# A change to a kernel

A Trainium2 kernel in raw Bass. Each change is traced through the code before it is run; then its result is given, and at the end why.

## The inputs

The reference program's inputs, by name, type and shape:

~~~text
x: float32 [64, 128, 256]
ctx_1024: float32 [64, 128, 256]
L0_xattn_Wq: float32 [256, 16]
L0_xattn_bq: float32 [16]
L0_xattn_Wout: float32 [256, 256]
L0_xattn_bout: float32 [256]
L0_ffn_w_gate: float32 [704, 256]
L0_ffn_w_up: float32 [704, 256]
L0_ffn_w_down: float32 [256, 704]
~~~

## The kernel

This version passes the check below. Parts that the changes do not touch are left out, as marked.

~~~python
import math
from contextlib import ExitStack
import concourse.bass as bass
from concourse import mybir
ALU = mybir.AluOpType
ACT = mybir.ActivationFunctionType
AX = mybir.AxisListType
F32 = mybir.dt.float32
F16 = mybir.dt.float16
BF16 = mybir.dt.bfloat16
U16 = mybir.dt.uint16
U32 = mybir.dt.uint32
P = 128
B, L, D = 64, 128, 256
DH = 16
HEADS = D // DH
FF = 704
K_TOP = 12
BLK = 16
NBX = D // BLK
NBH = FF // BLK
ROWS8 = L // HEADS
LN_EPS = 1e-5
KC = D // P
# ... lines 25 to 40 left out
QT = 4
NQ = B // QT
AHEAD = 4
SLOT = P // QT
GU_CH = 2 * FF // P
SEGS = [(256 * c, 256 * min(2, GU_CH - c)) for c in range(0, GU_CH, 2)] + [(256 * GU_CH + FF * j, FF) for j in range(2)]
WCOLS = 256 * GU_CH + 2 * FF
N_GU = len(SEGS) - 2
W_FIRST = 2
NP = B // 2
IH = BLK // 2
RUN_H, RUN_X = 2 * NBH, 2 * NBX
K_H, K_HQ, K_XQ, K_W, K_R = 3, 3, 4, 4, 3
NS = 2 * (NBH + NBX)
SC0 = -2
# ... lines 56 to 60 left out
def need(eng, sem, count):
    if not isinstance(count, int) or count > 0:
        eng.wait_ge(sem, count)
def high_half(ap):
    return ap.bitcast(U16).rearrange("p (n two) -> p n two", two=2)[:, :, 1]
def build(nc, x, ctx, wq, bq, wout, bout, w_gate, w_up, w_down, out):
    es = ExitStack()
    with es:
# ... lines 69 to 76 left out
        ident = sb("ident", [P, P])
        ident16 = sb("ident16", [P, P], F16)
        ones = sb("ones", [P, P])
# ... lines 80 to 89 left out
        w_raw = sb("w_raw", [P, WCOLS])
# ... lines 91 to 96 left out
        w_inv = sb("w_inv", [P, 2])
        w_fac = sb("w_fac", [P, 2])
        inv_gu = sb("inv_gu", [P, 1])
        inv_out = sb("inv_out", [P, 1])
        h_in = sb("h_in", [P, 1])
        out_fac = sb("out_fac", [P, 1])
        tiny = sb("tiny", [P, NS])
        root = sb("root", [P, 1])
        h_tmp = sb("h_tmp", [P, 2])
# ... lines 106 to 110 left out
        ident_out = sb("ident_out", [P, P])
# ... lines 112 to 120 left out
        top = sb("top", [P, 2, 8])
# ... lines 122 to 137 left out
        sl = sb("sl", [P, 2, 2 * NS], F16)
        hb = sb("hb", [P, 2 * FF])
        y_h = sb("y_h", [P, 2 * FF])
# ... lines 141 to 145 left out
        attn = w_raw[:, 2 * FF:2 * FF + 4 * DA].rearrange("p (a t n) -> p a t n", a=2, t=2)
        xn = w_q[0][:, :].bitcast(F32)[:, 0:4 * D].rearrange("p (a n) -> p a n", a=2)
        y_x = w_raw[:, 2 * FF + 4 * DA + 2 * D:2 * FF + 4 * DA + 4 * D]
        a_xTf = a_xT[:, :, :, :].rearrange("p a c n -> p (a c n)")
        pick = w_raw[:, 0:4 * P].rearrange("p (j l) -> p j l", j=4)
# ... lines 151 to 156 stand in the diff
        hq = ctx16[:, 0:8 * FF].rearrange("p (a t n) -> p a t n", a=2, t=2)
        xq = ctx16[:, 8 * FF:8 * FF + 8 * D].rearrange("p (a t w n) -> p a t w n", a=2, t=2, w=2)
# ... lines 159 to 163 left out
        ps = es.enter_context(nc.psum_tensor("ps", [P, 8, 512], F32))
        def bank(k):
            return ps[:, k, :]
        def bank16(k):
            return ps[:, k, :].bitcast(F16).rearrange("p (c n) -> p c n", n=P)
        s = {n: sem(n) for n in (
            "w_loaded", "d_loaded", "c_steps", "small_loaded", "late_loaded", "x_loaded0", "x_loaded1", "x_loaded2", "x_loaded3",
            "c_loaded0", "c_loaded1", "c_loaded2", "c_loaded3", "attn_loaded0", "attn_loaded1",
            "stored0", "stored1", "stored2", "stored3", "consts", "w_steps", "w_pool", "w_spread", "w_lo", "w_hi", "w_split", "root_set", "w_tr", "w_ev",
# ... lines 173 to 179 stand in the diff
        stored = [s["stored0"], s["stored1"], s["stored2"], s["stored3"]]
        a_io = [s["a_io0"], s["a_io1"], s["a_io2"], s["a_io3"]]
# ... lines 182 to 201 left out
        def turn(i):
            k = i - W_FIRST
            return k // 2 if k >= 0 and k % 2 == 0 and k // 2 < N_GU else None
# ... lines 205 to 208 left out
        def finish_at(g):
            return seg_at(g) + (2 if g == N_GU else 1)
        def tile_of(w, t):
            return w.rearrange("p (ih t r) -> p t ih r", ih=IH, t=2)[:, t]
        def pair_ok(n):
            return 0 <= n < NP
        def tile_ok(i):
            return 0 <= i < B
# ... lines 217 to 221 left out
        FILLS = []
        for part in range(2):
            for kc in range(KC):
                FILLS.append(("gu", part, kc, 0))
                FILLS.append(("gu", part, kc, 1))
        for part in range(2):
# ... lines 228 to 234 stand in the diff
                eng.wait_ge(s["w_tr"], f + 1)
                src = bank16(f % 4 if f < GU_FILLS else 6 + f % 2)
                if kind == "gu":
                    last = eng.activation(guT[part][:, a, b * FF:(b + 1) * FF].rearrange("p (ih c il) -> p c ih il", ih=IH, il=2),
                                          src.rearrange("p c n -> p (c n)")[:, b * (FF % P):b * (FF % P) + FF].rearrange(
                                              "p (c ih il) -> p c ih il", ih=IH, il=2), ACT.Copy)
                else:
                    flat = src.rearrange("p c n -> p (c n)")
                    whole = b - 1 if part == 1 and a + b == LOCH else b
                    dst = (dT_hi if part == 0 else dT_lo)[:, a:a + b, :].rearrange("p c n -> p (c n)")
                    if whole < b:
                        eng.activation(dst[0:HALF, whole * D:b * D], flat[0:HALF, whole * D:b * D], ACT.Copy)
                    last = eng.activation(dst[:, 0:whole * D], flat[:, 0:whole * D], ACT.Copy)
                last.then_inc(s["w_ev"], 1)
        block = es.enter_context(nc.Block())
        @block.sync
        def _(sp):
# ... lines 252 to 256 left out
            def load_c(i):
                if i >= AHEAD:
                    sp.wait_ge(s["trc"], 2 * (i - AHEAD + 1))
# ... lines 260 to 264 left out
            sp.wait_ge(s["consts"], 2)
            sp.dma_start(wq_sb[:, :, 0:DH], wq.rearrange("(c p) n -> p c n", p=P)).then_inc(s["small_loaded"], 16)
            for t in range(QT):
                sp.dma_start(bq_col[SLOT * t:SLOT * t + DH, :], bq.rearrange("(n a) -> n a", a=1)).then_inc(s["small_loaded"], 16)
            load_c(1)
            half, whole = FF - FF // P * P, FF // P
            for m, w in enumerate((w_gate, w_up)):
                c0, r0 = m * (whole + 1), m * half
                sp.dma_start(w_raw[:, c0 * D:(c0 + whole) * D].rearrange("p (c n) -> p c n", n=D),
                             w[r0:r0 + whole * P].rearrange("(c p) n -> p c n", p=P)).then_inc(s["w_loaded"], 16)
# ... lines 275 to 284 stand in the diff
            sp.wait_ge(s["g_ev"], 1)
            sp.dma_start(g_dram.rearrange("p (a n) -> p a n", a=2), g2[:, :].unsqueeze(1).broadcast_to([P, 2, P])).then_inc(s["g_io"], 16)
            sp.wait_ge(s["g_io"], 16)
            sp.dma_start(dg[:, :], bass.AP(g_dram.tensor, 0, [[2 * P + 1, P], [1, P]])).then_inc(s["g_io"], 16)
            sp.wait_ge(s["t_steps"], 7)
            sp.dma_start(w_dram.rearrange("p (a n) -> p a n", a=2), w2[:, :].unsqueeze(1).broadcast_to([P, 2, P])).then_inc(s["t_io"], 16)
            sp.wait_ge(s["t_io"], 16)
            sp.dma_start(cT[:, :], bass.AP(w_dram.tensor, P, [[2 * P - 1, P], [1, P]])).then_inc(s["t_io"], 16)
            def load_attn(n):
                if n >= 4:
                    sp.wait_ge(s["x1_done"], n - 1)
                if n == 2 or n % (NP // 4) == 0:
                    sp.wait_ge(a_io[n // (NP // 4)], 16)
                for t in range(2):
                    row = (2 * n + t) * ROWS8 * DA
                    sp.dma_start(attn[:, n % 2, t, :], bass.AP(a_dram.tensor, row, [[0, HEADS], [DA, ROWS8], [1, DA]])
                                 ).then_inc(attn_loaded[n % 2], 16)
            def turn_h(i):
# ... lines 303 to 309 stand in the diff
            def turn_x(n):
                sp.wait_ge(s["x4_steps"], K_XQ * (n + 1))
                need(sp, s["gu_done"], 2 * (n - 1))
                sp.dma_start_transpose(xqT[:, n % 2, :, :], xq[:, n % 2].rearrange("p t w n -> p (t w n)")).then_inc(xT[n % 2], 16)
            def store(i):
                sp.wait_ge(s["o_done"], i + 1)
                sp.dma_start(out[i], of[:, i % 4, :]).then_inc(stored[i % 4], 16)
            def store_attn(g):
                sp.wait_ge(s["t_steps"], 12 + g)
                sp.dma_start(a_dram[P * g:P * (g + 1), :], a_sb[:, g, :]).then_inc(a_io[g], 16)
# ... lines 320 to 324 left out
            load_attn(3)
            for st in range(FIRST, END):
# ... lines 327 to 340 stand in the diff
            for p in range(4):
                sp.wait_ge(stored[p], 4 * B)
        @block.gpsimd
        def _(pool):
            pool.memset(wq_sb[:], 0.0).then_inc(s["consts"], 1)
            pool.memset(bq_col[:], 0.0).then_inc(s["consts"], 1)
            pool.memset(ident[:], 0.0).then_inc(s["consts"], 1)
            pool.memset(ones[:], 1.0).then_inc(s["consts"], 1)
# ... lines 349 to 353 left out
            pool.affine_select(out=ident[:], in_=ident[:], compare_op=ALU.not_equal, fill=1.0, base=0,
                               pattern=[[-1, P]], channel_multiplier=1).then_inc(s["consts"], 1)
            pool.wait_ge(s["consts"], 6)
# ... lines 357 to 362 stand in the diff
                p = i % 2
                pool.wait_ge(s["stats"], 2 * (i + 1))
                need(pool, s["proj"], i - 1)
                nm = neg_mean[:, QT * i:QT * (i + 1)]
                pool.tensor_tensor(nm, a_mv[:, p, :, 0], neg_one[:, :], ALU.mult)
# ... lines 368 to 370 left out
            rstd_a(0)
            rstd_a(1)
# ... lines 373 to 390 stand in the diff
                                   sh[:, 0, cols].rearrange(two, two=2), ALU.subtract).then_inc(s["z_sl"], 1)
            def low_h(j):
                pool.wait_ge(s["h4_steps"], K_HQ * (j + 1))
                pool.wait_ge(s["sl"], j + 1 - SC0 + 1)
                for t in range(2):
                    need(pool, hT[2 * (j % 2) + t], 16 * (j // 2))
                for t in range(2):
                    pool.tensor_tensor(
                        hq[:, j % 2, t, FF:2 * FF].rearrange("p (ih r) -> p ih r", ih=IH),
                        h_g.bitcast(F16).rearrange("p (ih t r) -> p t ih r", ih=IH, t=2)[:, t],
                        sl[:, (j + 1) % 2, t * RUN_H:(t + 1) * RUN_H].unsqueeze(1).broadcast_to([P, IH, RUN_H]),
                        ALU.mult).then_inc(s["loh"], 1)
            def low_scales(st):
                if scaled(st):
# ... lines 405 to 410 left out
                    need(pool, s["loh"], 2 * (st - 2))
                    two = "p (b two) -> p b two"
                    pool.tensor_tensor(sl[:, st % 2, 2 * n0:2 * n1].rearrange(two, two=2),
                                       bm[:, 1, n0:n1].unsqueeze(2).broadcast_to([P, n1 - n0, 2]),
                                       sh[:, st % 2, 2 * n0:2 * n1].rearrange(two, two=2), ALU.subtract).then_inc(s["sl"], 1)
# ... lines 416 to 422 stand in the diff
                if st == NP:
                    for t in range(2):
# ... lines 425 to 428 left out
                if pair_ok(n):
                    pool.wait_ge(s["sq_done"], n + 1)
                    need(pool, s["xn_ready"], n - 1)
                    pool.tensor_scalar(s_ve[:, n % 2], s_sq[:, n % 2], 1.0 / D, LN_EPS, ALU.mult, ALU.add).then_inc(s["pool_st"], 1)
# ... lines 433 to 435 left out
                    pool.tensor_tensor(s_nmr[:, n % 2], s_nm[:, n % 2], s_r[:, n % 2], ALU.mult).then_inc(s["pool_st"], 1)
# ... lines 437 to 439 left out
                if pair_ok(n) and n >= 2:
                    pool.wait_ge(attn_loaded[n % 2], 32 * (n // 2))
                    if n == 2:
                        pool.wait_ge(s["x1_done"], 2)
                    need(pool, s["yx_done"], n - 2)
                    need(pool, s["pool_st"], K_R * (n - 1))
                    x1 = xs[:, 2 * n:2 * n + 2, :]
# ... lines 447 to 454 stand in the diff
                act.wait_ge(s["w_steps"], finish_at(g) + 3)
                act.activation(chunks_of(w_q[0], g), runs_of(g), ACT.Copy).then_inc(s["w_hi"], 1)
            def split(t, c, y, done, at, unit):
                top = high_half(y).bitcast(BF16)
                act.activation(c.bitcast(BF16), top, ACT.Square, scale=ANCHOR_SLOPE * unit).then_inc(done, 1)
                act.activation(t.bitcast(F16), top, ACT.Copy, scale=STICKY * unit).then_inc(done, 1)
                act.wait_ge(done, at + 1)
                act.activation(c.bitcast(BF16), c.bitcast(BF16), ACT.Square, bias=root[:, 0:1]).then_inc(done, 1)
            def w_split(g):
                n = SEGS[g][1]
                act.wait_ge(s["w_steps"], scaled_at(g))
                if g == 0:
                    act.wait_ge(s["root_set"], 1)
                split(scratch(h_t, g), scratch(h_c, g), scratch(y_h, g), s["w_split"], 3 * g, 1.0)
            def evac_x(i, u):
                act.wait_ge(s["trx"], 2 * i + u + 1)
# ... lines 471 to 478 left out
            def keep_v(g):
                act.wait_ge(s["v_tr"], QT * (g + 1))
                n = QT * QT
                act.activation(v_all[:, n * DH * g:n * DH * (g + 1)].rearrange("p (t d) -> p t d", d=DH),
                               bank(6).rearrange("p (t d) -> p t d", t=n)[:, :, 0:DH], ACT.Copy).then_inc(s["v_ev"], 1)
            for i in range(NQ):
# ... lines 485 to 489 left out
                if turn(i) is not None:
                    w_split(turn(i))
                if turn(i - 2) is not None:
                    w_hi(turn(i - 2))
            act.wait_ge(s["g_done"], NQ)
            act.activation(g_bias[:, :], bank(7)[:, P:P + 1], ACT.Copy).then_inc(s["g_col"], 1)
# ... lines 496 to 507 stand in the diff
                act.activation(sil[:, i % 2, :], gu_out(i)[:, 0:FF], ACT.Silu, scale=inv_gu[:, 0:1]).then_inc(s["sil_done"], 1)
            def residual(i):
                act.wait_ge(s["d_done"], i + 1)
                need(act, stored[i % 4], 16 * (i // 4))
                act.activation(of[:, i % 4, :], bank(6 + i % 2)[:, 0:D], ACT.Copy, scale=inv_out[:, 0:1]).then_inc(s["o_done"], 1)
            def last_split(t):
                cols, two = slice(t * RUN_H, (t + 1) * RUN_H), "p (b two) -> p b two"
                act.wait_ge(s["z_scale"], 2 * t + 1)
                act.wait_ge(s["h4_steps"], K_HQ * (NP - 2))
# ... lines 517 to 523 stand in the diff
                act.wait_ge(s["z_split"], 3 * t + 1)
                act.activation(c.bitcast(BF16), c.bitcast(BF16), ACT.Square, bias=root[:, 0:1]).then_inc(s["z_split"], 1)
            def normalise_x(e):
                if pair_ok(e):
                    act.wait_ge(s["pool_st"], K_R * (e + 1))
                    need(act, s["yx_done"], e - 1)
                    for t in range(2):
                        last = act.activation(xn[:, e % 2, t * D:(t + 1) * D], xs[:, 2 * e + t, :], ACT.Identity,
                                              scale=s_r[:, e % 2, t:t + 1], bias=s_nmr[:, e % 2, t:t + 1])
                    last.then_inc(s["xn_ready"], 1)
            def square_x(b):
                if pair_ok(b):
                    act.wait_ge(s["x1_done"], b + 1)
                    need(act, s["pool_st"], K_R * (b - 2) + 1)
                    need(act, s["sq_done"], b)
                    for t in range(2):
                        last = act.activation(sq_out[:, t, :], xs[:, 2 * b + t, :], ACT.Square, bias=s_nm[:, b % 2, t:t + 1],
                                              accum_out=s_sq[:, b % 2, t:t + 1])
                    last.then_inc(s["sq_done"], 1)
            def scale_high(st):
                if scaled(st):
                    n0, n1 = scaled(st)
                    act.wait_ge(s["sc_steps"], 2 * (st - SC0) + 1)
                    need(act, s["sl"], st - SC0 - 1)
                    need(act, s["h4_steps"], K_HQ * (st - 2))
                    need(act, s["x4_steps"], K_XQ * min(st + 1, NP))
                    act.activation(sh[:, st % 2, 2 * n0:2 * n1].rearrange("p (b two) -> p b two", two=2),
                                   bm[:, 1, n0:n1].unsqueeze(2).broadcast_to([P, n1 - n0, 2]), ACT.Copy
                                   ).then_inc(s["sh_done"], 1)
            def split_x(n):
                if pair_ok(n):
                    act.wait_ge(s["yx_done"], n + 1)
                    need(act, s["x4_steps"], K_XQ * n)
                    split(x_t[:, :], x_c[:, :], y_x, s["x_split"], 3 * n, X_SCALE)
            def split_h(j):
                act.wait_ge(s["yh_done"], j + 1)
                need(act, s["h4_steps"], K_HQ * (j - 1) + 2)
                split(h_t[:, :], h_c[:, :], y_h[:, :], s["h_split"], 3 * j, X_SCALE)
            def residuals(i):
                if tile_ok(i):
# ... lines 564 to 602 stand in the diff
        def _(pe):
            pe.wait_ge(s["consts"], 7)
            def turn_c(i, u):
# ... lines 606 to 612 left out
                last.then_inc(s["trc"], 1)
# ... lines 614 to 637 left out
            def spread_largest(part, dst):
                pe.wait_ge(s["w_steps"], 2 + part * (seg_at(N_GU - 1) + K_W))
                pe.matmul(dst, w_max[:, part:part + 1].broadcast_to([P, P]), ident[:, :], start=True, stop=True
                          ).then_inc(s["w_spread"], 1)
            def correlate(i):
# ... lines 643 to 650 left out
                pe.transpose(bank(6)[:, P * (i % QT):P * (i % QT + 1)], kT[:, i % 2, :], ident[:, :]).then_inc(s["v_tr"], 1)
            for i in range(NQ):
# ... lines 653 to 662 left out
                if i == W_FIRST:
                    spread_largest(0, bank(7)[:, 0:P])
                if i >= 1:
                    project(i - 1)
                if i >= 2:
# ... lines 668 to 673 stand in the diff
            pe.wait_ge(s["evc"], 2 * NQ)
            def transpose_weights(f):
                kind, part, a, b = FILLS[f]
                need(pe, s["w_ev"], f - 3 if f < GU_FILLS else f - 1)
                dst = bank16(f % 4 if f < GU_FILLS else 6 + f % 2)
# ... lines 679 to 697 left out
                                                    w_q[part][:, o + col:o + col + m], ident16[:, :])
# ... lines 699 to 706 stand in the diff
            for f in range(EARLY, GU_FILLS):
                transpose_weights(f)
            for _ in range(8):
                pe.matmul(bank(6)[:, 0:P], ones[:, :], ident[:, :], start=True, stop=True)
# ... lines 711 to 713 left out
            for h in range(2):
                pe.matmul(bank(5 + 2 * h)[:, 0:DA], cT[:, :], wout_sb[:, h, :], start=True, stop=True).then_inc(s["t_pe"], 1)
            pe.wait_ge(s["v_ev"], NQ // QT)
            pe.wait_ge(s["w_ev"], GU_FILLS)
            v_rows = v_all[:, :].rearrange("p (n two) -> p n two", two=2)
            for g in range(4):
# ... lines 720 to 725 left out
                if g == 1:
                    pe.wait_ge(s["t_steps"], 12)
                    pe.wait_ge(s["pick_set"], 2)
                    for j in range(4):
                        pe.matmul(bank(PICK_BANK[j])[:, 0:DA], pick[:, j, :], a_sb[:, 0, :], start=True, stop=True).then_inc(s["picked"], 1)
# ... lines 731 to 739 left out
            def down(j):
# ... lines 741 to 746 left out
                        pe.matmul(dst, hqT[:, j % 4, c, :], dT_lo[:, c, :], start=False, stop=False)
# ... lines 748 to 756 stand in the diff
                gu_bank(i, 0)
                gu_bank(i, 1).then_inc(s["gate_done"], 1)
                gu_bank(i, 2).then_inc(s["gu_done"], 1)
            for n in range(NP + 4):
                if tile_ok(2 * n - 7):
# ... lines 762 to 775 stand in the diff
                    down(2 * n - 6)
        @block.vector
        def _(dve):
            ws, n_gu = s["w_steps"], 256 * GU_CH // BLK
# ... lines 780 to 785 left out
            def w_segment(g):
                o, n = SEGS[g]
                nb, b0 = n // BLK, o // BLK
                at = seg_at(g)
                shape = [P, IH, nb, 2]
                runs = "p (ih b il) -> p ih b il"
                y = scratch(y_h, g)
                need(dve, s["w_split"], 3 * min(g, N_GU))
                dve.tensor_tensor(y.rearrange(runs, ih=IH, il=2),
                                  w_raw[:, o:o + n].rearrange("p (b ih il) -> p ih b il", ih=IH, il=2),
                                  w_rs[:, b0:b0 + nb].unsqueeze(1).unsqueeze(3).broadcast_to(shape), ALU.mult).then_inc(ws, 1)
                if g in (0, N_GU):
                    cols, part = cols_of(g)
                    dve.wait_ge(ws, at + 1)
                    dve.tensor_scalar(w_s[:, cols], w_s[:, cols], w_fac[:, part:part + 1], DOWN, ALU.mult, ALU.mult)
            def w_finish(g):
# ... lines 802 to 835 left out
                dve.tensor_tensor(qT[:, i % 2, 0:P], out[:, 0:P], qT[:, i % 2, 0:P], ALU.mult).then_inc(s["qk_ev"], 1)
            def w_prepare(part):
                cols = cols_of(part * N_GU)[0]
                at = part * (seg_at(N_GU - 1) + K_W)
                dve.wait_ge(s["d_loaded"] if part else s["w_loaded"], 16 if part else 16 * N_PIECES)
                dve.tensor_reduce(w_bm[:, cols], w_raw[:, BLK * cols.start:BLK * cols.stop].rearrange("p (b i) -> p b i", i=BLK),
                                  AX.X, ALU.max, apply_absolute_value=True).then_inc(ws, 1)
                dve.wait_ge(ws, at + 1)
                dve.tensor_reduce(w_max[:, part:part + 1], w_bm[:, cols], AX.X, ALU.max).then_inc(ws, 1)
                dve.tensor_scalar(w_s[:, cols], w_bm[:, cols], SIXTH, TINY, ALU.mult, ALU.max).then_inc(ws, 1)
                dve.wait_ge(ws, at + 3)
                dve.reciprocal(w_rs[:, cols], w_s[:, cols]).then_inc(ws, 1)
            def w_largest(part, src):
                dve.wait_ge(s["w_spread"], part + 1)
                dve.tensor_reduce(w_pow[:, part:part + 1], src, AX.X, ALU.max).then_inc(s["w_pool"], 1)
            def w_scales(part):
                one = slice(part, part + 1)
                at = part * (seg_at(N_GU - 1) + K_W)
                dve.wait_ge(s["w_pool"], part + 1)
                dve.tensor_scalar(w_pow[:, one].bitcast(U32), w_pow[:, one].bitcast(U32), 0x7F800000, None, ALU.bitwise_and
                                  ).then_inc(ws, 1)
                dve.wait_ge(ws, at + 5)
                dve.tensor_scalar(w_inv[:, one], w_pow[:, one], 2.0 ** -50, 2.0 ** -13, ALU.max, ALU.mult).then_inc(ws, 1)
                dve.wait_ge(ws, at + 6)
                dve.reciprocal(w_fac[:, one], w_inv[:, one]).then_inc(ws, 1)
# ... lines 861 to 872 left out
            for i in range(NQ):
                if i + 2 < NQ:
                    stats_a(i + 2)
                if i == 0:
# ... lines 877 to 882 stand in the diff
                    w_finish(turn(i - 1))
# ... lines 884 to 889 stand in the diff
            dve.tensor_scalar(h_tmp[:, 1:2], w_inv[:, 0:1], w_inv[:, 0:1], 2.0 ** (5 + 26), ALU.mult, ALU.mult).then_inc(cs, 1)
            dve.wait_ge(cs, 2)
            dve.memset(tiny[:, :], TINY * X_SCALE)
            dve.tensor_scalar(h_in[:, 0:1], h_tmp[:, 0:1], inv_gu[:, 0:1], DOWN / X_SCALE, ALU.mult, ALU.mult).then_inc(cs, 1)
            dve.wait_ge(cs, 3)
# ... lines 895 to 902 stand in the diff
            dve.wait_ge(s["m_sums"], 1)
            dve.tensor_scalar(wout_sb[:, :, D], m_sum[:, 0:2], -1.0 / D, None, ALU.mult)
            dve.tensor_scalar(bout_bc[:, D:DA], m_sum[:, 2:3], -1.0 / D, None, ALU.mult).then_inc(s["m_sums"], 1)
# ... lines 906 to 908 left out
            dve.tensor_scalar(corr[:, 0, 0:P], bank(4)[:, 0:P], 1.0 / (B * DH), None, ALU.mult).then_inc(ts, 1)
            dve.memset(corr[:, 1, P:P + 4], big)
            dve.wait_ge(ts, 1)
            dve.max(top[:, 0, :], corr[:, 0, 0:P]).then_inc(ts, 1)
            dve.wait_ge(ts, 2)
            dve.tensor_scalar(nmx[:, :], top[:, 0, 0:1], -1.0, None, ALU.mult).then_inc(ts, 1)
            dve.match_replace(corr[:, 1, 0:P], top[:, 0, :], corr[:, 0, 0:P], -big).then_inc(ts, 1)
            dve.wait_ge(ts, 4)
            dve.max(top[:, 1, :], corr[:, 1, :]).then_inc(ts, 1)
            dve.wait_ge(ts, 5)
            dve.match_replace(corr[:, 2, :], top[:, 1, :], corr[:, 1, :], -big).then_inc(ts, 1)
            dve.wait_ge(s["t_exp"], 1)
            dve.wait_ge(ts, 6)
            dve.scalar_tensor_tensor(out=w2[:, :], in0=corr[:, 2, 0:P], scalar=-big, in1=wexp[:, :],
                                     op0=ALU.is_equal, op1=ALU.mult).then_inc(ts, 1)
            dve.wait_ge(ts, 7)
# ... lines 925 to 939 stand in the diff
                dve.tensor_scalar(wp[:, h, :], bank(5 + 2 * h)[:, 0:DA], tsum[:, 1:2], None, ALU.mult).then_inc(ts, 1)
            for g in range(4):
                dve.wait_ge(s["t_pe"], 4 + g)
                dve.tensor_tensor(a_sb[:, g, :], bank(A_BANK[g])[:, 0:DA], bout_bc[:, :], ALU.add).then_inc(ts, 1)
                if g < 2:
                    first, step = PICK_BANK[2 * g], PICK_BANK[2 * g + 1] - PICK_BANK[2 * g]
                    part = ps[:, first:first + step + 1:step, 0:DA]
                    dve.wait_ge(s["picked"], 2 * g + 2)
# ... lines 948 to 953 stand in the diff
                dve.wait_ge(s["sil_done"], i + 1)
                dve.wait_ge(s["gu_done"], i + 1)
                if i >= 2:
                    dve.wait_ge(s["yh_done"], i // 2)
# ... lines 958 to 962 left out
            def times_runs(dst, q, scale, n):
                return dve.tensor_tensor(dst.rearrange("p t (ih r) -> p ih t r", ih=IH),
                                         q.bitcast(F16).rearrange("p (ih t r) -> p ih t r", ih=IH, t=2),
                                         scale.rearrange("p (t r) -> p t r", t=2).unsqueeze(1).broadcast_to([P, IH, 2, n]), ALU.mult)
            def last_scale(t):
                cols = slice(t * NBH, (t + 1) * NBH)
                dve.wait_ge(hs, K_H * (NP - 1) + 1 + t)
                dve.wait_ge(sc, 2 * (NP - SC0))
                dve.wait_ge(s["sl"], NP - SC0)
                dve.tensor_reduce(bm[:, 0, cols], tile_of(hb[:, :], t).rearrange("p ih (b il) -> p b ih il", il=2), AX.XY,
                                  ALU.max, apply_absolute_value=True).then_inc(s["z_grid"], 1)
                dve.wait_ge(s["z_grid"], t + 1)
                dve.scalar_tensor_tensor(out=bm[:, 1, cols], in0=bm[:, 0, cols], scalar=SIXTH * X_SCALE, in1=tiny[:, cols],
                                         op0=ALU.mult, op1=ALU.max).then_inc(s["z_scale"], 1)
                dve.wait_ge(s["z_scale"], 2 * t + 1)
# ... lines 978 to 984 stand in the diff
            def last_grid(t):
                c, tt = tile_of(z_c, t), tile_of(z_t, t)
                dve.wait_ge(s["z_split"], 3 * (t + 1))
                offset(c, tt).then_inc(s["z_grid"], 1)
                dve.wait_ge(s["z_grid"], 2 * t + 3)
                grid(c, tt).then_inc(s["z_grid"], 1)
                dve.wait_ge(s["z_grid"], 2 * t + 4)
                need(dve, hT[2 * ((NP - 1) % 2) + t], 16 * ((NP - 1) // 2))
                dst = hq[:, (NP - 1) % 2, t]
                for part, scale in ((0, sh), (1, sl)):
                    if part:
                        dve.wait_ge(s["z_sl"], t + 1)
                    last = dve.tensor_tensor(dst[:, part * FF:(part + 1) * FF].rearrange("p (ih r) -> p ih r", ih=IH), c.bitcast(F16),
                                             scale[:, 0, t * RUN_H:(t + 1) * RUN_H].unsqueeze(1).broadcast_to([P, IH, RUN_H]), ALU.mult)
                last.then_inc(s["z_done"], 1)
            def offset_h(p):
                dve.wait_ge(s["h_split"], 3 * (p + 1))
# ... lines 1002 to 1014 stand in the diff
            def grid_x(xa):
                dve.wait_ge(x4, K_XQ * xa + 1)
                grid(x_c[:, :], x_t[:, :]).then_inc(x4, 1)
            def products_x(xa):
                dve.wait_ge(x4, K_XQ * xa + 2)
                need(dve, xT[xa % 2], 16 * (xa // 2))
                dve.wait_ge(s["sl"], xa - 1 - SC0)
                times_runs(xq[:, xa % 2, :, 0, :], x_c[:, :], sh[:, xa % 2, 2 * RUN_H:2 * NS], RUN_X).then_inc(x4, 1)
                times_runs(xq[:, xa % 2, :, 1, :], x_c[:, :], sl[:, xa % 2, 2 * RUN_H:2 * NS], RUN_X).then_inc(x4, 1)
# ... lines 1024 to 1038 left out
            def scales(st):
                if scaled(st):
# ... lines 1041 to 1046 left out
                    dve.scalar_tensor_tensor(out=bm[:, 1, n0:n1], in0=bm[:, 0, n0:n1], scalar=SIXTH * X_SCALE, in1=tiny[:, n0:n1],
                                             op0=ALU.mult, op1=ALU.max).then_inc(sc, 1)
            def inverses(st):
                if scaled(st):
# ... lines 1051 to 1053 left out
                    dve.reciprocal(bm[:, 2, n0:n1], bm[:, 1, n0:n1]).then_inc(sc, 1)
            def largest_x(n):
                if pair_ok(n):
                    dve.wait_ge(s["xn_ready"], n + 1)
                    dve.tensor_reduce(bm[:, 0, RUN_H:NS], xn[:, n % 2, :].rearrange("p (b i) -> p b i", i=BLK), AX.X, ALU.max,
# ... lines 1059 to 1065 stand in the diff
                if st <= 0:
                    largest_x(xb)
                if pair_ok(j) and st < NP:
# ... lines 1069 to 1071 left out
                if st < NP:
                    if pair_ok(p):
                        offset_h(p)
# ... lines 1075 to 1093 stand in the diff
                        largest_x(st + 3)
# ... lines 1095 to 1111 stand in the diff
    import numpy as _np
    import concourse.bacc as _bacc
# ... lines 1114 to 1125 left out
~~~

## The check

Each version is built for the chip and then run in the instruction-level simulator with its race detector on. The run must end, and the outputs must be finite and agree with the reference within bounds. A version can fail by a data race, a semaphore race, a deadlock, NaN or inf, wrong values, a read of memory that it has not written, or a refusal by the build. The simulator fills memory that was never written with NaN and refuses most reads of bytes that still belong to an earlier tile. The race detector takes semaphore waits and drains, with what follows from them, as order. Queue order serves between TensorE's matmuls and transposes, except in the row-tile case below; on another engine it does not order a compute instruction's write after an earlier compute instruction's read, whatever the distance. It also counts as data races, when nothing orders them, two engines on one PSUM bank and 32-partition quadrant, reads included; two matmuls from different row tiles of one tiling mode into one bank and quadrant; and two Pool instructions in which different Q7 cores both read or both write the same 16 partitions, the cores being counted from each operand's start partition. A wait on an engine's compute instruction covers its earlier compute instructions. Most reads of SBUF or PSUM bytes last written under another tensor's name are refused, padding included.

## Change 1, to the kernel above

~~~diff
--- before.py
+++ after.py
@@ -151,6 +151,7 @@
         of = a_xTf[:, 4 * D:8 * D].rearrange("p (a n) -> p a n", a=4)
         sq_out = w_raw[:, 2 * FF + 4 * DA + 4 * D:2 * FF + 4 * DA + 6 * D].rearrange("p (t n) -> p t n", t=2)
         h_g = w_q[1][:, 0:2 * FF].bitcast(U16)
+        z_y = w_raw[:, 2 * FF:4 * FF]
         z_c = w_q[1][:, 2 * FF:4 * FF].bitcast(U16)
         z_t = w_q[1][:, 4 * FF:6 * FF].bitcast(U16)
         ctx16 = ctx_sb[:, :, :, :].rearrange("p a t d -> p (a t d)").bitcast(F16)
@@ -173,7 +174,7 @@
             "stats", "pool_a", "wq_sum", "r_ev", "wq_mid", "trx", "trc", "evx", "evc", "proj", "qk_ev", "v_tr", "v_ev",
             "q_bias", "g_done", "g_col", "g_ev", "g_io", "t_steps", "t_pe", "t_exp", "t_io", "a_io0", "a_io1", "a_io2", "a_io3", "m_sums", "pick_set", "picked",
             "x1_done", "sq_done", "pool_st", "xn_ready", "x_max", "sc_steps", "sh_done", "sl", "x_split", "yx_done", "x4_steps",
-            "h_steps", "h_split", "yh_done", "h4_steps", "loh", "z_scale", "z_sh", "z_sl", "z_y", "z_split", "z_grid", "z_done", "o_done", "id_out",
+            "h_steps", "h_split", "yh_done", "h4_steps", "loh", "z_lo", "z_scale", "z_sh", "z_sl", "z_y", "z_split", "z_grid", "z_done", "o_done", "id_out",
             "hT0", "hT1", "hT2", "hT3", "xT0", "xT1", "gate_done", "gu_done", "sil_done", "d_done")}
         x_loaded = [s["x_loaded0"], s["x_loaded1"], s["x_loaded2"], s["x_loaded3"]]
         c_loaded = [s["c_loaded0"], s["c_loaded1"], s["c_loaded2"], s["c_loaded3"]]
@@ -228,7 +229,7 @@
             n = DCH if part == 0 else LOCH
             for c0 in range(0, n, 4):
                 FILLS.append(("d", part, c0, min(4, n - c0)))
-        EARLY, GU_FILLS = 5, 2 * 2 * KC
+        EARLY, GU_FILLS = 4, 2 * 2 * KC
         def evacuate_weights(eng, fills):
             for f in fills:
                 kind, part, a, b = FILLS[f]
@@ -275,10 +276,11 @@
                 sp.dma_start(w_raw[m * half:m * half + half, whole * D:(whole + 1) * D], w[(1 - m) * whole * P:(1 - m) * whole * P + half]
                              ).then_inc(s["w_loaded"], 16)
             for i in range(2, NQ):
+                if i == NQ - 2:
+                    down_v = w_raw[:, 256 * GU_CH:WCOLS].rearrange("p (c n) -> p c n", n=FF)
+                    sp.dma_start(down_v, w_down.rearrange("(c p) n -> p c n", p=P)).then_inc(s["d_loaded"], 16)
                 load_x(i)
                 load_c(i)
-            down_v = w_raw[:, 256 * GU_CH:WCOLS].rearrange("p (c n) -> p c n", n=FF)
-            sp.dma_start(down_v, w_down.rearrange("(c p) n -> p c n", p=P)).then_inc(s["d_loaded"], 16)
             sp.dma_start(bout_bc[:, 0:D], bout.rearrange("(a n) -> a n", a=1).broadcast_to([P, D])
                          ).then_inc(s["late_loaded"], 16)
             sp.dma_start(wout_sb[:, :, 0:D], wout.rearrange("(c p) n -> p c n", p=P)).then_inc(s["late_loaded"], 16)
@@ -303,7 +305,10 @@
                 if i // 2 == NP - 1:
                     sp.wait_ge(s["z_done"], i % 2 + 1)
                 else:
-                    sp.wait_ge(s["loh"], i + 1)
+                    if i // 2 >= NP - 3:
+                        sp.wait_ge(s["z_lo"], i // 2 - NP + 4)
+                    else:
+                        sp.wait_ge(s["loh"], i + 1)
                     sp.wait_ge(s["h4_steps"], K_HQ * (i // 2 + 1))
                 need(sp, s["d_done"], i - 3)
                 sp.dma_start_transpose(hqT[:, i % 4, :, :], hq[:, (i // 2) % 2, i % 2, :]).then_inc(hT[i % 4], 16)
@@ -327,14 +332,15 @@
                 if pair_ok(st - 3) and st <= NP + 1:
                     turn_h(2 * st - 6)
                     turn_h(2 * st - 5)
+                if tile_ok(2 * st - 8):
+                    store(2 * st - 8)
                 if st == NP + 1:
+                    store(2 * st - 7)
                     turn_h(2 * NP - 2)
                     turn_h(2 * NP - 1)
-                if tile_ok(2 * st - 8):
-                    store(2 * st - 8)
                 if pair_ok(st + 1):
                     turn_x(st + 1)
-                if tile_ok(2 * st - 7):
+                if tile_ok(2 * st - 7) and st != NP + 1:
                     store(2 * st - 7)
                 if pair_ok(st + 6) and st + 6 >= 4:
                     load_attn(st + 6)
@@ -357,6 +363,8 @@
             pool.tensor_copy(ident16[:], ident[:]).then_inc(s["consts"], 1)
             def w_lo(g):
                 pool.wait_ge(s["w_hi"], g + 1)
+                if g + 1 < N_GU:
+                    pool.wait_ge(s["w_steps"], finish_at(g + 1) + 3)
                 pool.tensor_tensor(chunks_of(w_q[1], g), runs_of(g), chunks_of(w_q[0], g), ALU.subtract
                                    ).then_inc(s["w_lo"], 1)
             def rstd_a(i):
@@ -373,18 +381,20 @@
             for i in range(NQ):
                 if i + 2 < NQ:
                     rstd_a(i + 2)
-                if turn(i - 2) is not None:
-                    w_lo(turn(i - 2))
+                if turn(i - 3) is not None:
+                    w_lo(turn(i - 3))
             pool.wait_ge(s["w_split"], 3 * N_GU)
             pool.memset(pick[:, :, :], 0.0).then_inc(s["pick_set"], 1)
             pool.wait_ge(s["pick_set"], 1)
             pool.affine_select(out=pick.rearrange("p j (h r) -> p j h r", r=ROWS8), in_=pick.rearrange("p j (h r) -> p j h r", r=ROWS8),
                                compare_op=ALU.not_equal, fill=1.0, base=0, pattern=[[-ROWS8, 4], [0, HEADS], [-1, ROWS8]],
                                channel_multiplier=1).then_inc(s["pick_set"], 1)
+            w_lo(N_GU)
+            w_lo(N_GU + 1)
             def last_low_scales(t):
                 pool.wait_ge(s["z_scale"], 2 * t + 1)
                 pool.wait_ge(s["z_sh"], t + 1)
-                pool.wait_ge(s["loh"], 2 * (NP - 2))
+                pool.wait_ge(s["z_lo"], 1)
                 cols, two = slice(t * RUN_H, (t + 1) * RUN_H), "p (b two) -> p b two"
                 pool.tensor_tensor(sl[:, 0, cols].rearrange(two, two=2),
                                    bm[:, 1, t * NBH:(t + 1) * NBH].unsqueeze(2).broadcast_to([P, NBH, 2]),
@@ -416,7 +426,7 @@
             for st in range(FIRST, END):
                 if st == NP:
                     low_scales(NP - 1)
-                if pair_ok(st - 3) and st <= NP + 1:
+                if pair_ok(st - 3) and st < NP:
                     low_h(st - 3)
                 if 2 <= st < NP:
                     low_scales(st - 1)
@@ -447,8 +457,6 @@
                     pool.tensor_tensor(x1, x1, attn[:, n % 2, :, 0:D], ALU.add)
                     pool.tensor_tensor(s_nm[:, n % 2], neg_mean[:, 2 * n:2 * n + 2], attn[:, n % 2, :, D], ALU.add
                                        ).then_inc(s["x1_done"], 1)
-                if st in (0, 1):
-                    w_lo(N_GU + st)
         @block.scalar
         def _(act):
             def w_hi(g):
@@ -496,12 +504,13 @@
             act.wait_ge(s["g_col"], 1)
             act.activation(g2[:, :], bank(7)[:, 0:P], ACT.Identity, bias=g_bias[:, 0:1]).then_inc(s["g_ev"], 1)
             keep_v(NQ // QT - 1)
-            evacuate_weights(act, range(EARLY))
+            w_split(N_GU)
+            w_split(N_GU + 1)
             act.wait_ge(s["t_steps"], 3)
             act.activation(wexp[:, :], corr[:, 0, 0:P], ACT.Exp, bias=nmx[:, 0:1]).then_inc(s["t_exp"], 1)
-            evacuate_weights(act, range(EARLY, GU_FILLS))
-            w_split(N_GU)
-            w_split(N_GU + 1)
+            evacuate_weights(act, range(GU_FILLS))
+            w_hi(N_GU)
+            w_hi(N_GU + 1)
             act.preload_act_table(ACT.Silu)
             def silu(i):
                 act.wait_ge(s["gate_done"], i + 1)
@@ -517,7 +526,7 @@
                 act.activation(sh[:, 0, cols].rearrange(two, two=2),
                                bm[:, 1, t * NBH:(t + 1) * NBH].unsqueeze(2).broadcast_to([P, NBH, 2]), ACT.Copy).then_inc(s["z_sh"], 1)
                 act.wait_ge(s["z_y"], t + 1)
-                top = tile_of(high_half(y_h[:, :]).bitcast(BF16), t)
+                top = tile_of(high_half(z_y).bitcast(BF16), t)
                 c, tt = tile_of(z_c, t), tile_of(z_t, t)
                 act.activation(c.bitcast(BF16), top, ACT.Square, scale=ANCHOR_SLOPE * X_SCALE).then_inc(s["z_split"], 1)
                 act.activation(tt.bitcast(F16), top, ACT.Copy, scale=STICKY * X_SCALE).then_inc(s["z_split"], 1)
@@ -564,39 +573,43 @@
                     residual(i)
             for st in range(FIRST, END):
                 j, n = st - 1, st + 2
-                if st in (0, 1):
-                    w_hi(N_GU + st)
-                if st <= 0:
-                    if st < 0:
-                        scale_high(st)
-                        split_x(n)
+                if st < 0:
+                    scale_high(st)
+                    split_x(n)
                     normalise_x(st + 3)
                     square_x(st + 4)
-                    if st == 0:
-                        scale_high(st)
-                        split_x(n)
-                        silu(0)
-                        silu(1)
+                    if st >= -2:
+                        evacuate_weights(act, range(GU_FILLS + 2 + st, GU_FILLS + 3 + st))
+                elif st == 0:
+                    silu(0)
+                    normalise_x(st + 3)
+                    square_x(st + 4)
+                    scale_high(st)
+                    silu(1)
+                    split_x(n)
+                    evacuate_weights(act, range(GU_FILLS + 2, GU_FILLS + 3))
                 elif st < NP:
                     residuals(2 * st - 8)
                     square_x(st + 4)
                     scale_high(st)
                     silu(2 * st)
-                    if st == 2:
-                        evacuate_weights(act, range(GU_FILLS + 2, len(FILLS)))
+                    if st == 1:
+                        evacuate_weights(act, range(GU_FILLS + 3, GU_FILLS + 4))
                     normalise_x(st + 3)
                     residuals(2 * st - 7)
                     silu(2 * st + 1)
-                    if st == 1:
-                        evacuate_weights(act, range(GU_FILLS, GU_FILLS + 2))
                     split_h(j)
                     split_x(n)
+                    if st == 1:
+                        evacuate_weights(act, range(GU_FILLS + 4, len(FILLS)))
                 elif st == NP:
+                    residual(2 * st - 8)
+                    residual(2 * st - 7)
                     last_split(0)
-                    residual(2 * st - 8)
+                    residual(2 * st - 6)
+                    residual(2 * st - 5)
                     last_split(1)
-                    residual(2 * st - 7)
-                else:
+                elif st > NP + 1:
                     residuals(2 * st - 8)
                     residuals(2 * st - 7)
         @block.tensor
@@ -668,6 +681,7 @@
                     correlate(i - 2)
             project(NQ - 1)
             correlate(NQ - 2)
+            spread_largest(1, bank(4)[:, 3 * P:4 * P])
             correlate(NQ - 1)
             pe.wait_ge(s["w_lo"], N_GU)
             pe.wait_ge(s["evx"], 2 * NQ)
@@ -699,8 +713,6 @@
                 last.then_inc(s["w_tr"], 1)
             for f in range(EARLY):
                 transpose_weights(f)
-            pe.wait_ge(s["qk_ev"], NQ)
-            spread_largest(1, bank(5)[:, 0:P])
             pe.wait_ge(s["g_io"], 32)
             pe.wait_ge(s["qk_ev"], NQ)
             pe.matmul(bank(4)[:, 0:P], ones[:, :], dg[:, :], start=True, stop=True).then_inc(s["t_pe"], 1)
@@ -748,9 +760,13 @@
                 pe.matmul(dst, ident_out[:, :], xs[:, j, :], start=False, stop=True).then_inc(s["d_done"], 1)
             pe.wait_ge(s["t_steps"], 15)
             pe.wait_ge(s["w_ev"], GU_FILLS)
+            pe.wait_ge(s["x1_done"], 2)
+            pe.wait_ge(s["w_lo"], len(SEGS))
+            for f in range(GU_FILLS, GU_FILLS + 2):
+                transpose_weights(f)
             pe.wait_ge(s["id_out"], 1)
-            for _ in range(20):
-                pe.matmul(bank(6)[:, 0:P], ones[:, :], ident[:, :], start=True, stop=True)
+            for _ in range(28):
+                pe.matmul(bank(4)[:, 0:P], ones[:, :], ident[:, :], start=True, stop=True)
             def gate_and_up(i):
                 pe.wait_ge(xT[(i // 2) % 2], 16 * (i // 4 + 1))
                 need(pe, s["h_steps"], K_H * ((i - 2) // 2) + 1 + i % 2 if i >= 2 else 0)
@@ -762,14 +778,11 @@
                     down(2 * n - 7)
                 if pair_ok(n):
                     gate_and_up(2 * n)
-                    if n == 2:
-                        for f in range(GU_FILLS + 2, len(FILLS)):
-                            transpose_weights(f)
+                    if n == 1:
+                        transpose_weights(GU_FILLS + 3)
                     gate_and_up(2 * n + 1)
-                if n == 1:
-                    pe.wait_ge(s["w_lo"], len(SEGS))
-                    for f in range(GU_FILLS, GU_FILLS + 2):
-                        transpose_weights(f)
+                if n < 2:
+                    transpose_weights(GU_FILLS + 2 + 2 * n)
                 if n == 3:
                     pe.wait_ge(s["w_ev"], len(FILLS))
                 if tile_ok(2 * n - 6):
@@ -877,6 +890,8 @@
                     w_largest(0, bank(7)[:, 0:P])
                 if i >= 1:
                     evac_qk(i - 1)
+                if i == NQ - 2:
+                    w_prepare(1)
                 if i == W_FIRST:
                     w_scales(0)
                 if turn(i - 1) is not None:
@@ -884,6 +899,10 @@
                 if turn(i) is not None:
                     w_segment(turn(i))
             evac_qk(NQ - 1)
+            w_largest(1, bank(4)[:, 3 * P:4 * P])
+            w_scales(1)
+            w_segment(N_GU)
+            w_segment(N_GU + 1)
             cs = s["c_steps"]
             dve.tensor_scalar(inv_gu[:, :], w_inv[:, 0:1], DOWN / X_SCALE, None, ALU.mult)
             dve.tensor_scalar(h_tmp[:, 0:1], w_fac[:, 0:1], w_fac[:, 0:1], 2.0 ** (-5 - 26), ALU.mult, ALU.mult).then_inc(cs, 1)
@@ -895,8 +914,6 @@
             dve.tensor_scalar(tiny[:, 0:RUN_H], tiny[:, 0:RUN_H], h_tmp[:, 0:1], 1.0 / X_SCALE, ALU.mult, ALU.mult).then_inc(cs, 1)
             dve.wait_ge(cs, 4)
             dve.tensor_scalar(tiny[:, 0:RUN_H], tiny[:, 0:RUN_H], TINY_FLOOR * X_SCALE, None, ALU.max)
-            w_prepare(1)
-            w_largest(1, bank(5)[:, 0:P])
             dve.wait_ge(s["late_loaded"], 32)
             dve.tensor_reduce(m_sum[:, 0:2], wout_sb[:, :, 0:D], AX.X, ALU.add)
             dve.tensor_reduce(m_sum[:, 2:3], bout_bc[:, 0:D], AX.X, ALU.add).then_inc(s["m_sums"], 1)
@@ -925,15 +942,9 @@
             dve.tensor_reduce(tsum[:, 0:1], w2[:, :], AX.X, ALU.add).then_inc(ts, 1)
             dve.wait_ge(ts, 8)
             dve.reciprocal(tsum[:, 1:2], tsum[:, 0:1]).then_inc(ts, 1)
-            w_scales(1)
-            w_segment(N_GU)
-            w_segment(N_GU + 1)
-            dve.tensor_scalar(inv_out[:, :], w_inv[:, 1:2], h_tmp[:, 1:2], None, ALU.mult).then_inc(cs, 1)
-            dve.wait_ge(cs, 5)
-            dve.reciprocal(out_fac[:, :], inv_out[:, :]).then_inc(cs, 1)
-            dve.wait_ge(cs, 6)
-            dve.wait_ge(s["trx"], 2 * NQ)
-            dve.tensor_scalar(ident_out[:, :], ident[:, :], out_fac[:, 0:1], None, ALU.mult).then_inc(s["id_out"], 1)
+            dve.wait_ge(s["trc"], 2 * NQ)
+            w_finish(N_GU)
+            w_finish(N_GU + 1)
             for h in range(2):
                 dve.wait_ge(s["t_pe"], 2 + h)
                 dve.wait_ge(ts, 9)
@@ -948,6 +959,12 @@
                     x1 = xs[:, 2 * g:2 * g + 2, :]
                     dve.tensor_tensor(x1, x1, part[:, :, 0:D], ALU.add)
                     dve.tensor_tensor(s_nm[:, g, :], neg_mean[:, 2 * g:2 * g + 2], part[:, :, D], ALU.add).then_inc(s["x1_done"], 1)
+            dve.tensor_scalar(inv_out[:, :], w_inv[:, 1:2], h_tmp[:, 1:2], None, ALU.mult).then_inc(cs, 1)
+            dve.wait_ge(cs, 5)
+            dve.reciprocal(out_fac[:, :], inv_out[:, :]).then_inc(cs, 1)
+            dve.wait_ge(cs, 6)
+            dve.wait_ge(s["trx"], 2 * NQ)
+            dve.tensor_scalar(ident_out[:, :], ident[:, :], out_fac[:, 0:1], None, ALU.mult).then_inc(s["id_out"], 1)
             hs, sc, h4, x4 = s["h_steps"], s["sc_steps"], s["h4_steps"], s["x4_steps"]
             runs = "p (ih b il) -> p ih b il"
             def gate_up(i):
@@ -978,7 +995,7 @@
                 dve.reciprocal(bm[:, 2, cols], bm[:, 1, cols]).then_inc(s["z_scale"], 1)
             def last_y(t):
                 dve.wait_ge(s["z_scale"], 2 * t + 2)
-                dve.tensor_tensor(tile_of(y_h[:, :], t).rearrange("p ih (b il) -> p ih b il", il=2),
+                dve.tensor_tensor(tile_of(z_y, t).rearrange("p ih (b il) -> p ih b il", il=2),
                                   tile_of(hb[:, :], t).rearrange("p ih (b il) -> p ih b il", il=2),
                                   bm[:, 2, t * NBH:(t + 1) * NBH].unsqueeze(1).unsqueeze(3).broadcast_to([P, IH, NBH, 2]), ALU.mult
                                   ).then_inc(s["z_y"], 1)
@@ -1002,13 +1019,18 @@
                 offset(h_c[:, :], h_t[:, :]).then_inc(h4, 1)
             def grid_h(p):
                 dve.wait_ge(h4, K_HQ * p + 1)
-                need(dve, s["loh"], 2 * p)
+                need(dve, s["loh"], 2 * min(p, NP - 3))
+                if p == NP - 2:
+                    dve.wait_ge(s["z_lo"], 1)
                 dve.tensor_tensor(h_g.bitcast(F16), h_c[:, :].bitcast(BF16), h_t[:, :].bitcast(F16), ALU.subtract).then_inc(h4, 1)
             def high_h(p):
                 dve.wait_ge(h4, K_HQ * p + 2)
                 for t in range(2):
                     need(dve, hT[2 * (p % 2) + t], 16 * (p // 2))
                 times_runs(hq[:, p % 2, :, 0:FF], h_g, sh[:, (p + 1) % 2, 0:2 * RUN_H], RUN_H).then_inc(h4, 1)
+            def low_h(p):
+                dve.wait_ge(s["sl"], p + 2 - SC0)
+                times_runs(hq[:, p % 2, :, FF:2 * FF], h_g, sl[:, (p + 1) % 2, 0:2 * RUN_H], RUN_H).then_inc(s["z_lo"], 1)
             def offset_x(xa):
                 dve.wait_ge(s["x_split"], 3 * (xa + 1))
                 offset(x_c[:, :], x_t[:, :]).then_inc(x4, 1)
@@ -1059,7 +1081,7 @@
                                       apply_absolute_value=True).then_inc(s["x_max"], 1)
             for st in range(FIRST, END):
                 j, p, xa, xb = st - 1, st - 2, st + 1, st + 2
-                if st <= 1 and pair_ok(xa):
+                if st <= 0 and pair_ok(xa):
                     offset_x(xa)
                     grid_x(xa)
                     products_x(xa)
@@ -1075,19 +1097,22 @@
                     scales(st)
                     if pair_ok(p):
                         grid_h(p)
-                    if st >= 2 and pair_ok(xa):
+                    if st >= 1 and pair_ok(xa):
                         offset_x(xa)
-                    if pair_ok(p):
+                    if pair_ok(p) and st < NP - 1:
                         high_h(p)
-                    if st >= 2 and pair_ok(xa):
+                    if st >= 1 and pair_ok(xa):
                         grid_x(xa)
                     inverses(st)
-                    if st >= 2 and pair_ok(xa):
+                    if st >= 1 and pair_ok(xa):
                         products_x(xa)
                     if scaled(st):
                         dve.wait_ge(sc, 2 * (st - SC0) + 2)
                     if pair_ok(j):
                         scaling_h(j)
+                    if st == NP - 1:
+                        high_h(p)
+                        low_h(p)
                     if pair_ok(xb):
                         scaling_x(xb)
                     if st >= 0:
@@ -1095,17 +1120,16 @@
                 if st == NP:
                     gate_up(2 * j)
                     last_scale(0)
+                    last_y(0)
                     offset_h(p)
-                    last_y(0)
+                    grid_h(p)
+                    high_h(p)
+                    low_h(p)
                     gate_up(2 * j + 1)
                     last_scale(1)
                     last_y(1)
-                    grid_h(p)
-                    high_h(p)
                     last_grid(0)
                     last_grid(1)
-                if st in (-1, 0):
-                    w_finish(N_GU + 1 + st)
 _INS = ['x', 'ctx_1024', 'L0_xattn_Wq', 'L0_xattn_bq', 'L0_xattn_Wout', 'L0_xattn_bout', 'L0_ffn_w_gate',
         'L0_ffn_w_up', 'L0_ffn_w_down']
 def kernel(**inputs):
~~~

### Trace

1. Hunks in order.
- `z_y` becomes a new view `w_raw[:, 1408:2816]`, and semaphore `z_lo` is added.
- `EARLY` goes from 5 to 4.
- The `w_down` load moves to i = NQ-2 = 14.
- `turn_h` waits on `z_lo` for pairs 29 and 30. Stores at st = 33 are reordered.
- Pool: `w_lo` gains a `w_steps` wait and shifts to `turn(i - 3)`. `w_lo(6)` and `w_lo(7)` move before the main loop. `last_low_scales` waits on `z_lo`, and `low_h` stops at st < 32.
- ACT: `w_split(6,7)` come before the Exp, with the evacuations and `w_hi(6,7)` after it. The main loop is reordered, with four residuals at st = 32.
- PE: `spread_largest(1)` goes to bank 4, columns 384:512. Fills 8 and 9 move before the main loop, the warm-up moves to bank 4, and fills 10 to 12 are re-placed.
- DVE: `w_prepare(1)` runs at i = 14. `w_largest`, `w_scales` and `w_segment(6,7)` follow `evac_qk(15)`. `w_finish(6,7)` come earlier and `ident_out` later. A DVE `low_h` is added and the tail is reordered.

2. Constants. NQ = 16, NP = 32, GU_CH = 11, N_GU = 6, K_HQ = 3, SC0 = -2. `turn(i)` gives 0..5 at i = 2, 4, ..., 12. Pool's `turn(i - 3)` reaches 5 at i = 15, so all six `w_lo` still run. The SP loop ends with tile 63 = 2·35-7, so st reaches 35.

3. Do the `w_steps` increments keep their order? For part 1, `at = seg_at(5) + 4`, so `w_prepare(1)` must directly follow segment 5's steps. `w_finish(5)` runs at i = 13 and `w_prepare(1)` at i = 14, and i = 14 and 15 add no other segment. The sequence is unchanged.

4. Can the new `w_lo` wait form a cycle? `w_lo(0)` at Pool i = 5 needs `w_finish(1)`, which DVE runs at i = 5. Before that, DVE needs `evac_qk(4)`, hence `project(4)`, hence `rstd_a(4)`, issued by Pool at i = 2. The body of `w_finish` (802 to 835) is left out, so any wait of its on `w_lo` is not visible. No cycle appears in the printed lines.

5. `loh` and `z_lo` counts. Pool's `low_h` runs j = 0..28, so `loh` ends at 58.
- `grid_h` waits `2 * min(p, 29)`, at most 58.
- `turn_h` waits on `loh` for i ≤ 57.
- `low_scales(31)` needs `2 * 29` = 58.
- Pair 29 waits `z_lo ≥ 1` and pair 30 waits `z_lo ≥ 2`. DVE increments it at st = 31 (p = 29) and st = 32 (p = 30).

Every wait can be met.

6. DVE `low_h(29)` waits `sl ≥ 33`. `scale_high` shows that the count after `low_scales(st)` is st - SC0 + 1, so 33 is `low_scales(30)`, which Pool issues at st = 31. `low_h(30)` needs 34, which is `low_scales(31)`, the first thing Pool does at st = 32. `high_h(p)` sits directly before and holds the `hT` waits for the `hq` slot and the `h4` wait for `h_g`. `grid_h(30)` overwrites `h_g` only after `dve.wait_ge(s["z_lo"], 1)`.

7. Is `sh[:, 0]` overwritten under `high_h(29)`? `last_split` waits `h4_steps ≥ K_HQ * (NP - 2)` = 90, which is `high_h(29)`. For `sl[:, 0]`, read by `low_h(29)`, `last_low_scales` now waits `z_lo ≥ 1`. Both are ordered.

8. Is `z_y` free when `last_y(0)` writes it? DA is defined in a left-out line, and `DA` > 256 follows from `[:, D:DA]`. The range 1408:2816 then overlaps `attn`, possibly `y_x`, and the bytes between them. All are views of the single tensor `w_raw`, so the name check is met.
- The last `attn` readers are Pool's adds (`x1_done` = 32). Those precede `square_x(31)`, `pool_st`, `normalise_x(31)`, and DVE's `xn_ready` wait in `largest_x(31)`.
- The last `y_x` reader is `split_x(31)`, covered by `x_split ≥ 96` in `offset_x(31)` at st = 30.

ACT reads `z_y` after `z_y ≥ t + 1`.

9. Does the ACT tail deadlock? At st = 32, ACT runs `residual(56)`, `residual(57)`, `last_split(0)`, `residual(58)`, `residual(59)`, `last_split(1)`.
- PE order: n = 31 runs `down(55)`, gates 62 and 63, then `down(56)`. n = 32 runs `down(57)` and `down(58)`, and n = 33 runs `down(59)`.
- `down(58)` needs `turn_h(58)`, issued at SP st = 32 and released by `z_lo ≥ 1` from DVE st = 31.
- `residual(58)` needs `stored` of tile 54, and `residual(59)` needs tile 55, both stored at SP st = 31.
- At SP st = 33, `store(58)` and `store(59)` come before `turn_h(62)`, which waits on `z_done`. `turn_h(60)` and `turn_h(61)` wait on `z_lo ≥ 2`, which needs only `split_h(30)` and `low_scales(31)`.
- st = 33 now has no residuals, st = 34 handles 60 and 61, and st = 35 handles 62 and 63.

Each tile is handled once and the chain resolves.

10. Fills 8 to 12 and banks 6 and 7. The FILLS length depends on DCH and LOCH, which are left out. The indices used imply 13 fills.
- PE order is 8, 9, then 10 (n = 0), 11 and 12 (n = 1).
- ACT evacuates 8 at st = -2, 9 at st = -1, 10 at st = 0, and 11 and 12 at st = 1.
- `w_ev ≥ f - 1` guards reuse of each bank.
- Before fill 8, PE waits `t_steps ≥ 15` and `x1_done ≥ 2`, covering DVE's reads of the earlier bank contents. The warm-up left bank 6 because fill 8 now occupies it.
- Fill 11 needs evacuation 9, and `silu(3)` needs gate 3 after fill 11.
- The loop's down calls wait `w_ev ≥ len(FILLS)` at n = 3.

No cycle arises here.

11. Bank 4, `spread_largest(1)`. The PE sequence is `correlate(14)`, the spread into `bank(4)[:, 384:512]` with `start=True`, then `correlate(15)`. DVE then reads bank 4 in `w_largest(1)` after `w_spread ≥ 2`, while PE may be in `correlate(15)`. The Trainium skill's page "PSUM — Partial Sum Buffer" states that a first matmul clears the written-bits of its whole bank, and that two engines on one bank and quadrant collide even at disjoint columns. The printed lines put the accumulated correlation in bank 7 (`bank(7)[:, 0:P]`, `[:, P:P + 1]`) and the v transposes in bank 6, so that accumulation is untouched. The banks used by `turn_c`, the x transposes and `project` are left out. The spread follows `project(15)`.

12. The next printed PE write to bank 4 is `pe.matmul(bank(4)[:, 0:P], ones, dg)`, after `g_io ≥ 32` and `qk_ev ≥ 16`. Is it ordered after `w_largest(1)`? `qk_ev` = 16 fires at `evac_qk(15)`, one step before `w_largest(1)`, so that wait does not cover the read. `g_io` follows ACT's `g2`, which follows `g_done` from PE. Before this matmul PE waits on `w_lo ≥ 6`, `evx`, `evc` and, for fills 0 to 3, `w_ev ≥ f - 3 ≤ 0`. ACT's `w_split(6)` follows `g2` and is not awaited. `w_lo(5)` follows `w_hi(5)`, which follows `w_finish(5)`, all earlier than the read. Lines 679 to 697 and 711 to 713 are left out. Among the printed waits, none descends from `w_pool` = 2 or from any later DVE step. All 128 partitions are involved on both sides, so the DVE read and the PE write share bank 4 unordered. In the old code the read was from bank 5, a different bank.

13. Remaining moves. `w_finish(6,7)` gain `trc ≥ 32`. `w_split(6)` reuses `h_t` and `h_c` after the `w_steps` wait. `ident_out` is still awaited by `id_out`. `pick` overwrites `w_raw[:, 0:512]` after `w_split ≥ 18`, as before.

14. Weighing. The tail counts balance and no deadlock shows. The open fault is in step 12: DVE's read of bank 4 in `w_largest(1)` has no semaphore path to PE's `dg` matmul into the same bank. It holds on every schedule for a detector that takes waits and drains, with what follows from them, as order, and it is met before the main loop. The forecast is a PSUM bank race.

Verdict before the run: it fails with a data race (chance of passing: 25 in 100).

### Result

The version failed with a data race.

~~~text
PsumBankConflict: PSUM bank conflict (core 0): PE WRITE(ps) and the earlier DVE READ(ps) both use PSUM bank 4, partitions 0-31, and nothing orders them: the earlier instruction is DVE instruction #219 and engine PE is only synchronized with DVE instructions through #218.
Prior Instruction I-6914 : DVE TensorReduce wait:S[w_spread]>=2 out=[dt.float32@w_pow_set+1:[[2, 128], [1, 1]]] in=[dt.float32@ps_set+2432:[[4096, 128], [1, 128]]] op=AluOpType.max axis=AxisListType.X  update:S[w_pool]++1
Current Instruction I-3857 :  PE Matmult wait:S[qk_ev]>=16 out=[dt.float32@ps_set+2048:[[4096, 128], [1, 128]]] in=[dt.float32@dg_set:[[128, 128], [1, 128]], dt.float32@ones_set:[[128, 128], [1, 128]]] start_tensor_calc=True stop_tensor_calc=True tile_size=(128, 128) tile_position=(0, 0)  update:S[t_pe]++1
~~~

## Trying a fix

Step 12 found this fault. The earlier DVE instruction #219 is the `TensorReduce` of `w_largest(1)`, reading `ps` from 2432; PE's `dg` matmul writes from 2048, bank 4 too. `qk_ev` at 16 covers DVE only through #218. PE needs the read's own completion, `w_pool` at 2.

~~~diff
--- before.py
+++ after.py
@@ -715,4 +715,5 @@
                 transpose_weights(f)
             pe.wait_ge(s["g_io"], 32)
+            pe.wait_ge(s["w_pool"], 2)
             pe.wait_ge(s["qk_ev"], NQ)
             pe.matmul(bank(4)[:, 0:P], ones[:, :], dg[:, :], start=True, stop=True).then_inc(s["t_pe"], 1)
~~~

`w_largest(1)` raises `w_pool` to 2 when its read completes, so the `dg` matmul follows it. The reduction needs only `w_spread` at 2, which PE issues before `correlate(15)`, so the new wait should close no cycle. The warm-up on bank 4 comes later still. The remaining risk is a second fault hidden so far, in the moved `w_finish`, the reuse of `w_raw` by `z_y`, or the tail, where several views rest on left-out lines. Chance of passing: 73 in 100.

The patched version passed the check.

The pass confirms that ordering the `dg` matmul after the bank 4 read is enough for this check; the patched version was not run on a chip. The patch cures the fault; it holds that matmul, and what stands behind it in PE's queue, until the reduce has completed. The forecast's "needs only `w_spread` at 2" is too narrow: in DVE's queue the reduce also stands behind `evac_qk(15)`, whose `project(15)` PE issues earlier, so no cycle follows.

## Why change 1 failed

The deciding rule comes from the message and agrees with the Trainium skill's page "PSUM — Partial Sum Buffer": two engines on one bank and quadrant must be ordered, whatever the columns. Before the change the reduce read bank 5, so the same `dg` matmul met no such read. On a chip an overlap would raise `PSUM_COLLISION` and could corrupt `w_pow`; whether the two overlap in time was not run.

The trace in hindsight. The forecast was right, and step 12 decided it. The result settles the doubt left there about left-out PE lines: none of them orders that read. The printed code corrects two other steps. In step 8 the possible overlap of `z_y` with `y_x` does not arise: with `DA` above 256, `y_x` starts at column 2948 or later, past 2816. In step 9 `z_lo` ≥ 2 does not need only `split_h(30)` and `low_scales(31)`: on DVE `low_h(30)` also stands behind `gate_up(62)`, `last_scale(0)` and `last_y(0)`, which adds no cycle in the printed lines. Step 12 rested partly on left-out code in `transpose_weights`, step 11 on the unprinted banks of `project` and `turn_c`, step 4 on the unprinted `w_finish`, step 8 on DA, and step 10 on an inferred fill count of 13. The patched version passed as a whole, which agrees with the trace finding no deadlock in the tail.

To carry over. When a PSUM result moves to another bank, list the accesses by every engine to that bank in the same 32-partition quadrants, at any columns, reads included. For each pair on two different engines, check that the later one is ordered after the earlier one's completion. A wait before the later access in its own queue serves, if it descends from the earlier instruction itself or from a later compute instruction on that engine, not only from the instruction before it.
